# A change to a kernel

A Trainium2 kernel in raw Bass. Each change is traced through the code before it is run; then its result is given, and at the end why.

## The inputs

From the reference program:

~~~python
kernel_name = 'mk_flamingo_gated_d2_seqx_r4_3807a4'
~~~

The reference program's inputs, by name, type and shape:

~~~text
x: float32 [16, 256, 256]
ctx_1024: float32 [16, 256, 256]
g_xattn: float32 [2]
g_ffn: float32 [2]
L0_xattn_Wq: float32 [256, 256]
L0_xattn_bq: float32 [256]
L0_xattn_Wk: float32 [256, 256]
L0_xattn_bk: float32 [256]
L0_xattn_Wv: float32 [256, 256]
L0_xattn_bv: float32 [256]
L0_xattn_Wo: float32 [256, 256]
L0_xattn_bo: float32 [256]
L0_ffn_gate_w: float32 [8, 256]
L0_ffn_w1: float32 [8, 256, 896]
L0_ffn_w2: float32 [8, 896, 256]
L0_ffn_w3: float32 [8, 256, 896]
L1_xattn_Wq: float32 [256, 256]
L1_xattn_bq: float32 [256]
L1_xattn_Wk: float32 [256, 256]
L1_xattn_bk: float32 [256]
L1_xattn_Wv: float32 [256, 256]
L1_xattn_bv: float32 [256]
L1_xattn_Wo: float32 [256, 256]
L1_xattn_bo: float32 [256]
L1_ffn_router_weight: float32 [16, 256]
L1_ffn_e_bias: float32 [16]
L1_ffn_gate_w: float32 [16, 128, 256]
L1_ffn_up_w: float32 [16, 128, 256]
L1_ffn_down_w: float32 [16, 256, 128]
L1_ffn_sh_gate_w: float32 [256, 256]
L1_ffn_sh_up_w: float32 [256, 256]
L1_ffn_sh_down_w: float32 [256, 256]
~~~

## The kernel

This version passes the check below. Parts that the changes do not touch are left out, as marked.

~~~python
import math
from contextlib import ExitStack
import numpy as np
import concourse.bass as bass
from concourse import mybir
F32 = mybir.dt.float32
I32 = mybir.dt.int32
F16 = mybir.dt.float16
U32 = mybir.dt.uint32
ACT = mybir.ActivationFunctionType
ALU = mybir.AluOpType
AX = mybir.AxisListType
P = 128
D = 256
KT = D // P
B, S = 16, 256
TT = S // P
NT = B * TT
CAP = 80
RT = 8
RG = NT // RT
# ... lines 22 to 24 left out
G = H // GH
EPS = 1e-5
TILES1 = RT * 4 + 16
ROUTED = TILES1 * P
# ... lines 29 to 35 stand in the diff
GATHER_AT = {-3: (2, 3), -2: (4, 5), -1: (6, 7), 0: (8,), 1: (9,), 2: (10,), 3: (11,), 4: (12,), 5: (13,), 6: (14,), 7: (15,)}
COMBINE_AT = {-2: (2, 3), -1: (4, 5), 0: (6, 7), 1: (8,), 2: (9,), 3: (10,), 4: (11,), 5: (12,), 6: (13,), 7: (14,), 8: (15,)}
SCALE_AT = {-2: (1, 4, 6), 0: (2, 4, 6), 4: (3, 2, 3), 8: (4, 2, 3)}
def flamingo_kernel(nc, a, out):
    def sb(name, shape, dt):
        return nc.alloc_sbuf_tensor(name, shape, dt)
    sem = nc.alloc_semaphore
# ... lines 43 to 57 left out
    psum = nc.alloc_psum_tensor("ps", [P, 8, 512], F32)
    gidx = sb("gather_row", [P, NT, 2], U32)
    gw = sb("gather_weight", [P, NT, 2], F32)
# ... lines 61 to 76 left out
    routed = [nc.dram_tensor(f"routed{b}", (ROUTED, 2 * D), F16, kind="Internal").ap() for b in range(RG)]
# ... lines 78 to 96 left out
    got = [sem(f"g_gathered{u}") for u in range(NB)]
    combined, seq_stats = sem("g_combined"), sem("g_stats")
    in_scaled, scaled = sem("scale_chain_of_attention"), sem("scale_chain_of_experts")
    r_ready, zero_set = sem("r_constants_and_zeros"), sem("zero_set")
    xn_ready, x_hi, x_lo = sem("r_xn_ready"), sem("r_x_hi"), sem("r_x_lo")
# ... lines 102 to 159 left out
    def row_stats(dve, L, m):
        if L == 0:
            dve.wait_ge(x_loaded[m >= 2], 16 if m < 2 else 32)
        else:
            dve.wait_ge(combined, 4 * m + 4)
# ... lines 165 to 172 left out
    def scale_step(dve, L, group, k):
        first, end = SCALE_GROUPS[group]
        if L or group or k:
            dve.wait_ge(in_scaled, SCALE_STEPS * (len(SCALE_GROUPS) * L + group) + k)
        if k == 0:
            dve.wait_ge(seq_stats, 4 * (B * L + end))
        scale_ops(nc.vector, slice(first * TT, end * TT), k).then_inc(in_scaled, 1)
# ... lines 180 to 203 left out
    def route_normalise(act, L, q):
        act.wait_ge(scaled, PAIR_STEPS * (B // 2 * L + q // 2 + 1))
        if q >= 2:
            act.wait_ge(xT_done, B * L + q - 1)
            act.wait_ge(x_lo, B * L + q - 1)
# ... lines 209 to 220 left out
    def route_take(act, L, q, bank):
# ... lines 222 to 224 left out
        if q >= 4 and q % 4 == 0:
            act.wait_ge(lg_done, RG * L + q // 4)
# ... lines 227 to 234 left out
    def route_lower(pool, L, q):
        n, t0 = q // 4, q % 4 * TT
        pool.wait_ge(x_hi, B * L + q + 1)
        pool.tensor_tensor(row_halves[L][:, n % 3, t0:t0 + TT, 1, :], rows_xn[L][:, q % 2, :, :],
                           row_halves[L][:, n % 3, t0:t0 + TT, 0, :], ALU.subtract).then_inc(x_lo, 1)
# ... lines 240 to 317 left out
    def route_scatter(pool, n, j):
        if j == 0:
            pool.wait_ge(r_ready, R_READY)
            pool.wait_ge(idx_ready, n + 1)
            pool.wait_ge(x_lo, 4 * (n + 1))
# ... lines 323 to 325 left out
        pool.indirect_dma_start(disp, bass.IndirectOffsetOnAxis(ap=r_sidx[:, k, n * RT + t:n * RT + t + 1], axis=0),
                                r_xhl[:, n % 3, t, :, :].rearrange("p s d -> p (s d)").bitcast(F32), None,
                                bounds_check=E0 * ROWS0 - 1, oob_is_err=False).then_inc(sent[n % 2], 16)
# ... lines 329 to 331 left out
        last = pool.memset(qT2[:, :, :, :, DH:SLOT], 0.0)
# ... lines 333 to 345 left out
    def setup(v, kT2, qT2, half, later):
# ... lines 347 to 368 left out
        with nc.Block() as block:
            @block.sync
            def _(sp):
# ... lines 372 to 393 left out
                for first, end in ((2, 8), (8, 16)):
                    sp.dma_start(x[:, first * TT:end * TT, :], x_dram[:, first * TT:end * TT, :]).then_inc(x_loaded[1], 16)
# ... lines 396 to 503 left out
    r1_stack = ExitStack()
    E1, K1, NG = 16, 4, 4
    EG = E1 // NG
# ... lines 507 to 518 stand in the diff
                                ("filled", [P, RT], F32), ("tile_no", [P, TILES1], F32), ("digit", [P, QT], F32),
                                ("scores", [P, 2, RT, E1], F32), ("biased", [P, RT, E1], F32),
                                ("pair_max", [P, RT * NG, 2], F32), ("pair_min", [P, RT * NG, 2], F32),
                                ("g1", [P, RT * NG], F32), ("g2", [P, RT * NG], F32), ("g3", [P, RT * NG], F32),
                                ("above", [P, RT, NG, NG], F32), ("equal", [P, RT, NG, NG], F32), ("rank", [P, RT, NG], F32),
                                ("top", [P, RT, 8], F32), ("top_index", [P, RT, 8], U32), ("top_index_f", [P, RT, K1], F32),
                                ("one_hot", [P, RT, K1, E1], F32), ("chosen", [P, RT, E1], F32),
                                ("chosen16", [P, RT, E1], F16), ("picked", [P, RT, K1, E1], F32), ("weight", [P, RT, K1], F32),
# ... lines 527 to 530 left out
            r1[name] = r1_stack.enter_context(nc.sbuf_tensor("r1_" + name, shape, dt))
# ... lines 532 to 547 left out
    def route1_choose(dve, n, part):
        V = nc.vector
        s, sc, oh = r1["scores"][:, n % 2], r1["biased"], r1["one_hot"]
# ... lines 551 to 596 left out
    def route1_place(dve, n, part):
        V = nc.vector
        here = slice(n * RT, (n + 1) * RT)
        pos, tiles, end, first, erow = r1["positions"], r1["tiles"], r1["end"], r1["first"], r1["expert_row"]
# ... lines 601 to 606 left out
            link1(dve, V.tensor_tensor(r1["part"][:, :, :], r1["up_to"][:, :, :],
                                       tiles[:, :].unsqueeze(1).broadcast_to([P, E1, E1]), ALU.mult))
            link1(dve, V.tensor_reduce(end[:, :], r1["part"][:, :, :], AX.X, ALU.add))
# ... lines 610 to 637 left out
            link1(dve, V.tensor_scalar(r1["gather_weight"][:, here, :], tw[:, :, :], SCALE, gate[:, 3:4], ALU.mult, ALU.mult))
# ... lines 639 to 644 left out
    def route1_positions(pe, n, bank):
        pe.wait_ge(m1_ready, n + 1)
        mm, tri, msk = nc.tensor.matmul, r1["tri"], r1["chosen16"]
# ... lines 648 to 652 left out
        for t in range(RT):
            last = mm(psum[:, bank, 256:256 + E1], tri[:, 1, :], msk[:, t, :], start=t == 0, stop=t == RT - 1)
        return last
    def take_positions1(act, n, bank):
        if n:
            act.wait_ge(rows_ready, n)
        nc.scalar.activation(r1["positions"][:, :], psum[:, bank, 128:128 + RT * E1 + E1], ACT.Copy).then_inc(pos1_out, 1)
    def route1_scatter(pool, n, j, halves):
        t, k = j // K1, j % K1
# ... lines 662 to 667 stand in the diff
            return stack.enter_context(nc.sbuf_tensor(f"a{L}_{name}", shape, dt))
        causal_band = L == 1
        SPAN = 3 * P if causal_band else 2 * S
        xin = sb("ctx_in", [P, 2, TT, D], F32)
        xn = sb("xn", [P, 2, TT, D], F32)
        xT = sb("xT", [P, 2, KT, S], F16)
        cT = sb("cT", [P, 2, KT, S], F16)
# ... lines 675 to 679 left out
        K1 = sb("K1", [P, 4, G, S], F16)
# ... lines 681 to 690 left out
        if causal_band:
# ... lines 692 to 697 left out
            rows_xT[1] = sb("rows_xT32", [P, KT, RT * P], F32)
            row_halves[1] = r1["halves"]
# ... lines 700 to 706 stand in the diff
            pool.indirect_dma_start(yb[:, m % NB, t, k, :], None, expert_out,
                                    bass.IndirectOffsetOnAxis(ap=gidx[:, m * TT + t, k:k + 1], axis=0))\
                .then_inc(got[m % NB], 16)
        def combine(dve, m, k):
            if k == 0:
                dve.wait_ge(got[m % NB], 64 * (m // NB + 1))
            else:
                dve.wait_ge(combined, 4 * m + 2)
            for t in range(TT):
                xt = x[:, m * TT + t, :]
                nc.vector.scalar_tensor_tensor(xt, yb[:, m % NB, t, k, :], gw[:, m * TT + t, k:k + 1], xt,
                                               ALU.mult, ALU.add).then_inc(combined, 1)
# ... lines 719 to 746 left out
        def need(eng, name, m, k=0):
            if 0 <= m < B:
                value = (m if name in rope_only else B * L + m) * PER[name] + k + 1
                if waited_for.get((eng, name), 0) < value:
                    waited_for[eng, name] = value
                    eng.wait_ge(asem[name], value)
# ... lines 753 to 771 left out
        with nc.Block() as block:
            @block.sync
            def _(sp):
                def load(m):
                    need(sp, "tc", m - 2)
                    sp.dma_start(xin[:, m % 2, :, :], ctx_dram[m, :, :, :]).then_inc(ctx_in[m % 2], 16)
# ... lines 778 to 805 left out
                for i in range(-3, B):
# ... lines 807 to 820 left out
                    if i + 3 < B:
                        need(sp, "qh", i + 3)
                        need(sp, "ql", i + 3)
# ... lines 824 to 829 stand in the diff
                def input_transposes(m, bank, src, counter):
                    for c in range(KT):
                        for t in range(TT):
                            last = nc.tensor.transpose(psum[:, bank, c * S + t * P:c * S + (t + 1) * P],
                                                       src[:, m % 2, t, c * P:(c + 1) * P], ident32[:, :])
                    last.then_inc(asem[counter], 1)
                def project(t, bank, src, wt, bias, counter):
# ... lines 837 to 846 left out
                def scores_and_maxima(i, s):
# ... lines 848 to 868 left out
                    def score(kt, second):
# ... lines 870 to 877 left out
                        if kt == TT - 1 and second:
                            last.then_inc(asem["sc"], 1)
# ... lines 880 to 1019 left out
            def _(act):
# ... lines 1021 to 1027 left out
                def upper(dst, bank, counter):
                    A(dst, psum[:, bank, :].rearrange("p (c s) -> p c s", c=KT), ACT.Copy).then_inc(asem[counter], 1)
# ... lines 1030 to 1033 left out
                def take(m, k):
                    need(act, "av", m, 2 * k + 1)
                    need(act, "ot", m - 1, 1)
                    A(o[:, 2 * k:2 * k + 2, :], psum[:, 6, :].rearrange("p (g s) -> p g s", g=2), ACT.Copy)\
                     .then_inc(asem["take"], 1)
# ... lines 1039 to 1062 left out
                def route(i, s):
# ... lines 1064 to 1075 left out
                    if i % 4 == 0 and 0 <= n < 2 and s == 3 and L:
                        act.wait_ge(lg_done, RG + n + 1)
                        A(r1["scores"][:, n % 2, :, :], psum[:, 4, 0:RT * E1].rearrange("p (t e) -> p t e", e=E1), ACT.Exp,
                          scale=-1.0).then_inc(sg_ready, 1)
                    if L and s == 3 and i in ROUTE_PLACE and ROUTE_PLACE[i][0] < 2:
                        act.wait_ge(pos_done, RG + ROUTE_PLACE[i][0] + 1)
# ... lines 1082 to 1125 left out
            def _(pool):
# ... lines 1127 to 1139 left out
                def lower_q(m):
                    need(pool, "qh", m)
                    need_slots(pool, "q1", m - 1)
                    first = qT1[:, :, :, :].rearrange("p t h r -> p (t h) r")
                    pool.tensor_tensor(first[:, :, DH:SLOT], qf[:, :, :].rearrange("p t (h d) -> p (t h) d", d=DH),
                                       first[:, :, 0:DH], ALU.subtract).then_inc(asem["ql"], 1)
# ... lines 1146 to 1152 left out
                def route(i, s):
# ... lines 1154 to 1157 left out
                        route_scatter(pool, n, j + s // 2)
                    if L and i in ROUTE_SCATTER1:
                        n, j = ROUTE_SCATTER1[i]
# ... lines 1161 to 1166 stand in the diff
                        if 0 <= i < B and not causal_band:
                            mask(i, s)
                        route(i, s)
# ... lines 1170 to 1187 left out
            def _(dve):
# ... lines 1189 to 1208 left out
                def lower(dst, bank, hi, counter):
                    V.tensor_tensor(dst, psum[:, bank, :].rearrange("p (c s) -> p c s", c=KT), hi, ALU.subtract)\
                     .then_inc(asem[counter], 1)
# ... lines 1212 to 1228 left out
                def normalise(m, t):
                    heads = psum[:, 7, :].rearrange("p (h r) -> p h r", r=SLOT)
                    need(dve, "rd", m, t)
                    V.tensor_tensor(on[:, t, :].rearrange("p (h d) -> p h d", h=H), heads[:, :, 0:DH],
                                    rd[:, t, :].unsqueeze(2).broadcast_to([P, H, DH]), ALU.mult)\
                     .then_inc(asem["on"], 1)
# ... lines 1235 to 1247 left out
                for i in range(-3, B + 3):
                    for s in range(8):
                        x3, x1 = 0 <= i + 3 < B, 0 <= i + 1 < B
                        o1, o2, o3 = 0 <= i - 1 < B, 0 <= i - 2 < B, 0 <= i - 3 < B
                        if s == 3 and o2:
                            need(dve, "y", i - 2)
                            both = x[:, (i - 2) * TT:(i - 1) * TT, :]
# ... lines 1255 to 1315 left out
    x_in = [sem(f"f_x_in{u}") for u in range(3)]
# ... lines 1317 to 1319 left out
    w16 = nc.dram_tensor("experts_f16", (P, 2, 18, 768), F16, kind="Internal").ap()
    def moe0():
        FT = F0 // P
        CH = 256
# ... lines 1324 to 1330 left out
        XB, HB, YB = 3, 4, 2
        wl = w_load
        wh = fb("w_halves", [P, 2, 2, 3, WP0], F16)
# ... lines 1334 to 1338 left out
        ZR = 6
        PIECES = ROUTED // (P * ZR)
# ... lines 1341 to 1343 left out
        E1, WE1 = 18, 768
# ... lines 1345 to 1352 left out
        y_sent = [sem(f"m0f_y_sent{u}") for u in range(YB)]
        zeroed = sem("m0f_zeroed")
        LAST = STEPS * FT
        with nc.Block() as block:
            @block.sync
            def _(sp):
# ... lines 1359 to 1362 left out
                def load(q):
                    if q >= XB:
                        sp.wait_ge(h_done, (q - XB + 1) * FT)
                    if q < RG:
                        sp.wait_ge(sent[q % 2], 256 * (q // 2 + 1))
                    for t in range(CT):
                        r0 = q * CH + t * P
                        sp.dma_start_transpose(xT[:, q % XB, :, t * P:(t + 1) * P], disp[r0:r0 + P, :].bitcast(F16))\
                          .then_inc(x_in[q % XB], 16)
# ... lines 1372 to 1375 left out
                def store_next_layer(e):
                    sp.wait_ge(e_lo, e + 1)
                    sp.dma_start(w16[:, :, e, :], eh[:, e % 2, :, :]).then_inc(e_sent[e % 2], 16)
# ... lines 1379 to 1393 left out
            def _(pool):
# ... lines 1395 to 1403 left out
                for q in range(STEPS):
                    if q < RG * PIECES:
                        r0 = q % PIECES * P * ZR
# ... lines 1407 to 1409 left out
                    pool.dma_start(eo[q * CH:(q + 1) * CH, :].rearrange("(t p) d -> p t d", p=P), y[:, q % YB, :, :])\
                        .then_inc(y_sent[q % YB], 16)
                for u in range(YB):
                    pool.wait_ge(y_sent[u], 16 * (STEPS // YB))
                pool.wait_ge(zeroed, 16 * RG * PIECES)
            @block.tensor
            def _(pe):
                mm = nc.tensor.matmul
                def hidden(v):
                    q, f_ = v // FT, v % FT
                    u = q // NC % 2
                    if f_ == 0:
                        pe.wait_ge(x_in[q % XB], 16 * CT * (q // XB + 1))
# ... lines 1423 to 1434 left out
                def down(v):
# ... lines 1436 to 1440 left out
                    if f_ == 0 and q == 1:
                        pe.wait_ge(pos_read, 2 * RG)
# ... lines 1443 to 1460 left out
            def _(act):
                A = nc.scalar.activation
                def weights(e, m):
# ... lines 1464 to 1466 left out
                    A(wh[:, e % 2, 0, m, :], wl[:, m, :], ACT.Copy).then_inc(w_hi, 1)
# ... lines 1468 to 1482 left out
                for v in range(LAST):
# ... lines 1484 to 1488 left out
                    A(hsb[:, v % 2, :], psum[:, v % HB, 0:CH], ACT.Silu).then_inc(s_done, 1)
# ... lines 1490 to 1496 left out
            def _(dve):
# ... lines 1498 to 1502 left out
                def take(q):
                    dve.wait_ge(d_done, (q + 1) * FT)
                    if q >= YB:
                        dve.wait_ge(y_sent[q % YB], 16 * (q // YB))
                    bank = 4 + 2 * (q % 2)
                    V.tensor_copy(y[:, q % YB, :, :], psum[:, bank:bank + CT, 0:D]).then_inc(y_out, 1)
# ... lines 1509 to 1520 left out
                for v in range(LAST):
# ... lines 1522 to 1531 left out
                    if v % FT == 3 and v >= FT:
                        take(v // FT - 1)
                    if v % (NC * FT) in (FT, 2 * FT, 3 * FT) and v // (NC * FT) + 1 < E0:
                        weights(v // (NC * FT) + 1, v % (NC * FT) // FT - 1)
                take(STEPS - 1)
# ... lines 1537 to 1558 stand in the diff
            return r1["halves"][:, n] if n < 2 else later_halves[:, n - 2]
        hsb = sb("silu", [P, 2, CH], F32)
# ... lines 1561 to 1572 stand in the diff
        t_done, t_out = sem("m1_hidden_turned"), sem("m1_hiddenT_out")
        y_done, y_out, used = sem("m1_y_done"), sem("m1_y_out"), sem("m1_combined")
        y_sent = [sem(f"m1_y_sent{u}") for u in range(YB)]
        stored = sem("stored")
        H0 = CHUNKS0 * FT0
# ... lines 1578 to 1587 stand in the diff
        def unit_of_job(j, i):
            return 2 * j + i if j < JA else U1 + 2 * (j - JA) + i
        def last_unit(l):
            return 2 * l + 1 if l < L0 else U0 + l - L0 if l < L1 else U1 + 2 * (l - L1) + 1
        def gate_and_up(q):
            pair = psum[:, 2 * (q % 2):2 * (q % 2) + 2, :]
            if U0 <= q < U1:
                parts = pair.rearrange("p b (t m f) -> p (b t) m f", t=2, m=2)
                return parts[:, :, 0, :], parts[:, :, 1, :]
            return tuple(pair[:, m, :].rearrange("p (t f) -> p t f", t=QT) for m in range(2))
        def by_tile(t):
            return t.rearrange("p (t f) -> p t f", t=QT)
# ... lines 1600 to 1623 stand in the diff
                    sp.dma_start(eo[r // GROUPS][r0:r0 + CH, :].rearrange("(t p) d -> p t d", p=P), y[:, r % YB, :, :])\
                      .then_inc(y_sent[r % YB], 16)
                def finish(b):
                    sp.wait_ge(used, RT * K1 * (b + 1))
# ... lines 1628 to 1635 stand in the diff
                    if l < L1 + JB:
                        load(l)
                    if l >= LAG:
# ... lines 1639 to 1647 stand in the diff
            def _(pool):
                def scatter(b, first, end):
                    if first == 0:
                        pool.wait_ge(rows_ready, b + 1)
                        pool.wait_ge(x_lo, 2 * (b - 1))
                    for j in range(first, end):
                        route1_scatter(pool, b, j, halves(b))
                def gather(b, first, end):
                    if b == 0 and first == 0:
                        pool.wait_ge(x_lo, 4)
                        pool.wait_ge(lg_done, 2)
                    if first == 0:
                        for u in range(YB):
                            pool.wait_ge(y_sent[u], 16 * (b + 1) * GROUPS // YB)
                    for j in range(first, end):
                        t, k = j // K1, j % K1
                        nt = b * RT + t
                        if nt >= GB and k == 0:
                            pool.wait_ge(used, 2 * K1 * ((nt - GB) // 2 + 1))
                        pool.indirect_dma_start(
                            yb[:, nt % GB, k, :], None, eo[b],
                            bass.IndirectOffsetOnAxis(ap=rows[:, nt, k:k + 1], axis=0)).then_inc(got[nt % GB], 16)
# ... lines 1670 to 1680 stand in the diff
                mm = nc.tensor.matmul
                tr = nc.tensor.transpose
                in_bank4 = []
# ... lines 1684 to 1686 left out
                def round_of_xT(n, k):
                    half, c = k // 2, k % 2
                    pe.wait_ge(xn_ready, 2 * (n - 2) + half + 1)
                    bank4_free()
                    in_bank4.append((xT_out, 4 * (n - 2) + k + 1))
                    for t in range(QT):
                        last = tr(psum[:, 4, t * P:(t + 1) * P], xn[:, half * QT + t, c * P:(c + 1) * P], ident32[:, :])
                    last.then_inc(xT_done, 1)
                def router_logits(n):
                    pe.wait_ge(xT_out, 4 * (n - 1))
                    bank4_free()
                    in_bank4.append((sg_ready, n + 1))
                    route1_logits(pe, xT, 4).then_inc(lg_done, 1)
                def positions(n):
                    bank4_free()
                    in_bank4.append((pos1_out, n + 1))
                    route1_positions(pe, n, 4).then_inc(pos_done, 1)
                def rows_in(l):
                    pe.wait_ge(x_in[l % XB], X0[l % XB] + 16 * QT * (l // XB + 1))
                def shared_hidden(j, i):
                    q, l = unit_of_job(j, i), place_of_job(j)
                    rows_in(l)
                    pe.wait_ge(w_in[0], 16)
                    if q >= 2:
                        pe.wait_ge(g_done, H0 + q - 1)
                    for m in range(2):
                        k = 0
# ... lines 1714 to 1721 stand in the diff
                    for half in range(2):
                        if l:
                            pe.wait_ge(y_out, 2 * l - 1 + half)
                        for t in (2 * half, 2 * half + 1):
# ... lines 1726 to 1739 stand in the diff
                    packed = pe.value_load(te[0:1, r // GROUPS, r % GROUPS:r % GROUPS + 1])
                    return [pe.snap((packed >> (4 * t)) & (E1 - 1)) for t in range(QT)]
                def routed_hidden(r, half, experts):
                    q, l = U0 + r, L0 + r
# ... lines 1744 to 1746 left out
                    for t in (2 * half, 2 * half + 1):
                        k = 0
                        for d_ in range(KT):
                            for xs_, ws_ in ((0, 0), (0, 1), (1, 0)):
# ... lines 1751 to 1757 stand in the diff
                        last.then_inc(h_done, 1)
                def turn(r):
# ... lines 1760 to 1762 left out
                    for half in range(2):
                        for t in range(QT):
# ... lines 1765 to 1770 left out
                def routing_piece(r):
                    for n, r0 in PIECES_AT.items():
                        if 1 <= r - r0 <= 4:
                            round_of_xT(n, r - r0 - 1)
                        if r - r0 == 5:
                            router_logits(n)
                        if r - r0 == 8:
# ... lines 1778 to 1797 stand in the diff
                    routed_hidden(r, 0, experts[r])
                    routing_piece(r)
                    if r >= 2:
                        routed_down(r - 2, experts.pop(r - 2))
                    routed_hidden(r, 1, experts[r])
                    if r + 1 < NR:
# ... lines 1804 to 1824 stand in the diff
                def normalise(n, half):
                    if n == 2:
                        act.wait_ge(scaled, SCALED)
                    else:
                        act.wait_ge(xT_done, 2 * half + 2)
                        act.wait_ge(x_lo, half + 1)
                    for t in range(half * QT, (half + 1) * QT):
                        nt = n * RT + t
                        last = A(xn[:, t, :], x[:, nt, :], ACT.Identity, scale=rstd[:, nt:nt + 1], bias=nmr[:, nt:nt + 1])
                    last.then_inc(xn_ready, 1)
                def take(n, k):
                    half, c = k // 2, k % 2
                    if n > 2:
                        act.wait_ge(lg_done, 1)
                    act.wait_ge(xT_done, 4 * (n - 2) + k + 1)
                    A(xT[:, c, half * CH:(half + 1) * CH], psum[:, 4, :], ACT.Copy).then_inc(xT_out, 1)
                def upper(n, half):
                    t0 = half * QT
                    act.wait_ge(xn_ready, 2 * (n - 2) + half + 1)
                    A(halves(n)[:, t0:t0 + QT, 0, :], xn[:, t0:t0 + QT, :], ACT.Copy).then_inc(x_hi, 1)
                def score(n):
                    act.wait_ge(lg_done, n - 1)
                    A(r1["scores"][:, n % 2, :, :], psum[:, 4, 0:RT * E1].rearrange("p (t e) -> p t e", e=E1),
                      ACT.Sigmoid).then_inc(sg_ready, 1)
                def take_positions(n):
                    act.wait_ge(pos_done, n - 1)
                    take_positions1(act, n, 4)
                def silu(q):
                    act.wait_ge(h_done, H0 + q + 1)
                    if q >= 2:
                        act.wait_ge(g_done, H0 + q - 1)
                    A(by_tile(hsb[:, q % 2, :]), gate_and_up(q)[0], ACT.Silu).then_inc(s_done, 1)
                def upper_hidden(q):
                    act.wait_ge(g_done, H0 + q + 1)
                    if U0 <= q < U1:
                        if q >= U0 + 2:
                            act.wait_ge(t_done, q - U0 - 1)
                        A(hm[:, q % 2, 0, :], hp[:, q % 2, :], ACT.Copy).then_inc(hh, 1)
                    else:
                        l = q // 2 if q < U0 else L1 + (q - U1) // 2
                        if l:
                            act.wait_ge(y_done, 2 * l)
                        A(hT[:, q % 2, 0, :], hp[:, q % 2, :], ACT.Copy).then_inc(hh, 1)
                def evict(r):
                    for half in range(2):
                        act.wait_ge(y_done, 2 * (L0 + r) + half + 1)
                        if half == 0 and r >= YB:
                            act.wait_ge(y_sent[r % YB], 16 * (r // YB))
                        A(y[:, r % YB, 2 * half:2 * half + 2, :],
                          psum[:, 6 + half, :].rearrange("p (t d) -> p t d", d=D), ACT.Copy).then_inc(y_out, 1)
                def routing_before(r):
                    for n, r0 in PIECES_AT.items():
                        if 1 <= r - r0 <= 4:
                            take(n, r - r0 - 1)
                        if r - r0 == 5:
                            score(n)
                        if r - r0 == 8:
                            take_positions(n)
                def routing_behind(r):
                    for n, r0 in PIECES_AT.items():
                        if 0 <= r - r0 <= 1:
# ... lines 1886 to 1909 stand in the diff
                    if r:
                        upper_hidden(U0 + r - 1)
                    routing_before(r)
                    if r >= 2:
                        evict(r - 2)
                    routing_behind(r)
                silu(U1)
                silu(U1 + 1)
# ... lines 1918 to 1928 stand in the diff
                    upper_hidden(q + 1)
            @block.vector
            def _(dve):
                V = nc.vector
                def lower(n, half):
                    t0 = half * QT
                    dve.wait_ge(x_hi, 2 * (n - 2) + half + 1)
                    V.tensor_tensor(halves(n)[:, t0:t0 + QT, 1, :], xn[:, t0:t0 + QT, :], halves(n)[:, t0:t0 + QT, 0, :],
                                    ALU.subtract).then_inc(x_lo, 1)
# ... lines 1938 to 1948 left out
                def take_turned(r):
                    dve.wait_ge(t_done, r + 1)
                    dve.wait_ge(y_done, 2 * max(L0, L0 + r - 1))
                    V.tensor_copy(hT[:, r % 2, :, :], turned.rearrange("p (s n) -> p s n", s=2)).then_inc(t_out, 1)
                def combine(pair):
                    for t in range(2):
                        nt = 2 * pair + t
                        dve.wait_ge(got[nt % GB], GOT0 + 16 * K1 * (nt // GB + 1))
                    for k in range(K1):
                        for t in range(2):
                            nt = 2 * pair + t
                            V.scalar_tensor_tensor(x[:, nt, :], yb[:, nt % GB, k, :], gw[:, nt, k:k + 1], x[:, nt, :],
                                                   ALU.mult, ALU.add).then_inc(used, 1)
                        dve.wait_ge(used, 2 * K1 * pair + 2 * (k + 1))
                def add_job(j):
                    l = place_of_job(j)
                    for half in range(2):
                        dve.wait_ge(y_done, 2 * l + half + 1)
                        for t in (2 * half, 2 * half + 1):
                            nt = j * QT + t
                            last = V.scalar_tensor_tensor(x[:, nt, :], psum[:, 6 + half, (t % 2) * D:(t % 2 + 1) * D],
                                                          gate[:, 3:4], x[:, nt, :], ALU.mult, ALU.add)
                        last.then_inc(y_out, 1)
                    dve.wait_ge(y_out, 2 * (l + 1))
                def products_of_job(j):
                    product(unit_of_job(j, 0))
                    product(unit_of_job(j, 1))
                def lowers_of_job(j):
                    lower_hidden(unit_of_job(j, 0))
                    lower_hidden(unit_of_job(j, 1))
                def routing_piece(r):
                    for n, r0 in PIECES_AT.items():
# ... lines 1981 to 1985 left out
                        if r - r0 == 7:
                            route1_choose(dve, n, 2)
                            route1_choose(dve, n, 3)
                            route1_choose(dve, n, 4)
                        if r - r0 == 9:
                            route1_place(dve, n, 0)
                            route1_place(dve, n, 1)
                        if r - r0 == 10:
                            route1_place(dve, n, 2)
                        if r - r0 == 11:
# ... lines 1996 to 2022 stand in the diff
                    if r:
                        product(U0 + r - 1)
                        lower_hidden(U0 + r - 1)
                    routing_piece(r)
# ... lines 2027 to 2041 stand in the diff
    open_route1()
    attention(1)
# ... lines 2044 to 2088 left out
def _layout(inputs):
# ... lines 2090 to 2112 left out
    down = np.concatenate([i["L1_ffn_down_w"], i["L1_ffn_sh_down_w"].reshape(D, 2, P).transpose(1, 0, 2)])
# ... lines 2114 to 2127 left out
~~~

## The check

Each version is built for the chip and then run in the instruction-level simulator with its race detector on. The run must end, and the outputs must be finite and agree with the reference within bounds. A version can fail by a data race, a semaphore race, a deadlock, NaN or inf, wrong values, a read of memory that it has not written, or a refusal by the build. The simulator fills memory that was never written with NaN and refuses most reads of bytes that still belong to an earlier tile.

## Change 1, to the kernel above

~~~diff
--- before.py
+++ after.py
@@ -29,7 +29,7 @@
 EXPERT_ROWS = 8 * B * CAP
 NB = 4
 ROUTE_PLACE = {10: (0, 4), 14: (1, 4), 17: (2, 5)}
-ROUTE_SCATTER1 = {11: (0, 0), 12: (0, 8), 13: (0, 16), 14: (0, 24), 15: (1, 0), 16: (1, 8), 17: (1, 16), 18: (1, 24)}
+ROUTE_SCATTER1 = {11: (0, 0), 12: (0, 8), 13: (0, 16), 14: (0, 24), 15: (1, 0)}
 ROUTED_SEQS = (14, 8)
 ROUTE_SCATTER = {11: (0, 0), 12: (0, 4), 13: (0, 8), 14: (0, 12), 15: (1, 0), 16: (1, 4), 17: (1, 8)}
 SCALE_GROUPS = ((0, 2), (2, 4), (4, 8), (8, 12), (12, 16))
@@ -507,12 +507,13 @@
     QT = 4
     SCALE = 2.5
     GROUPS1 = TILES1 // QT
+    XB1, WE1, ROWS_T = 3, (2 * KT + 2) * P, 2 * KT * QT * P
     sg_ready, m1_ready, pos1_out = sem("r1_scores"), sem("r1_chosen"), sem("r1_positions_out")
     rows_ready, te_ready, r1_chain, ld1 = sem("r1_rows_ready"), sem("r1_tile_experts"), sem("r1_chain"), sem("r1_loaded")
     sent1 = [sem(f"r1_sent{b}") for b in range(RG)]
     r1 = {}
     def open_route1():
-        for name, shape, dt in (("halves", [P, 2, RT, 2, D], F16), ("gather_weight", [P, NT, K1], F32),
+        for name, shape, dt in (("space", [P, XB1 * ROWS_T + 2 * 2 * WE1], F16), ("halves", [P, 2, RT, 2, D], F16), ("gather_weight", [P, NT, K1], F32),
                                 ("routed_row", [P, NT, K1], U32), ("tile_expert", [P, RG, GROUPS1], I32),
                                 ("router", [P, KT, E1], F32), ("e_bias", [P, E1], F32), ("iota", [P, E1], F32),
                                 ("less", [P, NG, NG], F32), ("tri", [P, 2, P], F16), ("up_to", [P, E1, E1], F32),
@@ -662,6 +663,21 @@
         pool.indirect_dma_start(routed[n], bass.IndirectOffsetOnAxis(ap=r1["routed_row"][:, n * RT + t, k:k + 1], axis=0),
                                 halves[:, t, :, :].rearrange("p s d -> p (s d)"), None,
                                 bounds_check=ROUTED - 1, oob_is_err=False).then_inc(sent1[n], 16)
+    w1_in = [sem("m1_shared_weights_in"), sem("m1_routed_weights_in")]
+    def rows_of(place):
+        return r1["space"][:, place % XB1 * ROWS_T:(place % XB1 + 1) * ROWS_T].rearrange("p (a n) -> p a n", a=2 * KT)
+    def shared_weights():
+        return r1["space"][:, XB1 * ROWS_T:].rearrange("p (s e n) -> p s e n", s=2, e=2)
+    def turn_own_rows(sp, place, job, halves):
+        for t in range(QT):
+            sp.dma_start_transpose(rows_of(place)[:, :, t * P:(t + 1) * P],
+                                   halves[:, job % 2 * QT + t, :, :].rearrange("p s d -> p (s d)"))\
+              .then_inc(x_in[place % XB1], 16)
+    def turn_routed_rows(sp, place, r):
+        for t in range(QT):
+            r0 = (r % GROUPS1 * QT + t) * P
+            sp.dma_start_transpose(rows_of(place)[:, :, t * P:(t + 1) * P], routed[r // GROUPS1][r0:r0 + P, :])\
+              .then_inc(x_in[place % XB1], 16)
     def attention(L):
         stack = ExitStack()
         def sb(name, shape, dt):
@@ -700,7 +716,8 @@
         else:
             half = sb("half_above", [P, P], F32)
         if causal_band:
-            yb = sb("gathered", [P, NB, TT, 2, D], F32)
+            yb = r1["space"][:, 0:NB * TT * 2 * D * 2].bitcast(F32)\
+                .rearrange("p (n t k d) -> p n t k d", n=NB, t=TT, k=2)
         def gather(pool, m, t, k):
             if m >= NB and t == 0 and k == 0:
                 pool.wait_ge(combined, 4 * (m - NB + 1))
@@ -824,6 +841,14 @@
                         to_slots(i + 3, qT1, Q1, "q1")
                         if not causal_band:
                             slots_of_k(i + 3)
+                if causal_band:
+                    sp.wait_ge(combined, 4 * B)
+                    sp.dma_start(shared_weights(), w16[:, :, E1:E1 + 2, :]).then_inc(w1_in[0], 16)
+                    sp.wait_ge(x_lo, B + 4)
+                    for j in range(2):
+                        turn_own_rows(sp, j, j, r1["halves"][:, 0])
+                    sp.wait_ge(sent1[0], RT * 4 * 16)
+                    turn_routed_rows(sp, 2, 0)
             @block.tensor
             def _(pe):
                 mm = nc.tensor.matmul
@@ -1161,6 +1186,7 @@
                         if j + s == 0:
                             pool.wait_ge(rows_ready, n + 1)
                             pool.wait_ge(x_lo, B + 4 * (n + 1))
+                        need(pool, "sc", i, s)
                         route1_scatter(pool, n, j + s, r1["halves"][:, n])
                 for i in range(-3, B + 3):
                     for s in range(8):
@@ -1537,22 +1563,21 @@
         f.close()
         r0_stack.close()
     def moe1():
-        NE = E1 + 2
-        WE = (2 * KT + 2) * P
+        WE = WE1
         CH = QT * P
         TILES = TILES1
         ROWS = ROUTED
         GROUPS = GROUPS1
         NR = RG * GROUPS
-        JA, JB = 4, 4
+        JA, JB = 2, 6
         L0, U0 = JA, 2 * JA
         L1, U1 = L0 + NR, U0 + NR
-        XB, YB, GB = 3, 3, 4
+        XB, YB, GB = XB1, 3, 4
         eo = [nc.dram_tensor(f"routed_out{b}", (ROWS, D), F32, kind="Internal").ap() for b in range(RG)]
         stack = ExitStack()
         def sb(name, shape, dt):
             return stack.enter_context(nc.sbuf_tensor("m1_" + name, shape, dt))
-        wh = sb("w_halves", [P, 2, NE, WE], F16)
+        wh, ws = sb("w_halves", [P, 2, E1, WE], F16), shared_weights()
         later_halves = sb("x_halves", [P, 2, RT, 2, D], F16)
         gw, rows, te = r1["gather_weight"], r1["routed_row"], r1["tile_expert"]
         def halves(n):
@@ -1561,12 +1586,11 @@
         hp = sb("hidden", [P, 2, CH], F32)
         hm = sb("hidden_halves", [P, 2, 2, CH], F16)
         hT = sb("hiddenT", [P, 2, 2, CH], F16)
-        xd = sb("rowsT", [P, XB, 2 * KT, CH], F16)
         y = sb("y", [P, YB, QT, D], F32)
         with nc.sbuf_tensor("m1_xn", [P, RT, D], F32) as xn, nc.sbuf_tensor("m1_xT32", [P, KT, RT * P], F32) as xT:
             pass
         yb = sb("gathered", [P, GB, K1, D], F32)
-        w_in = [sem("m1_shared_weights_in"), sem("m1_routed_weights_in")]
+        w_in = w1_in
         xn_ready, xT_done, xT_out = sem("m1_xn_ready"), sem("m1_xT_done"), sem("m1_xT_out")
         x_hi, x_lo = sem("m1_x_hi"), sem("m1_x_lo")
         lg_done, pos_done = sem("m1_logits_done"), sem("m1_positions")
@@ -1578,10 +1602,12 @@
         X0 = [16 * 2 * len(range(u, CHUNKS0, XB)) for u in range(XB)]
         GOT0 = 64 * (B // NB)
         SCALED = 2 * PAIR_STEPS * (B // 2)
-        PIECES_AT = {3: 0}
+        PIECES_AT = {2: -3, 3: 7}
         PER_GROUP = 4
-        PACED = (("scatter", 2, 0), ("scatter", 3, 10), ("gather", 0, 18), ("gather", 1, 28), ("gather", 2, 40))
-        PAIR_AT = {21: 0, 23: 1, 25: 2, 27: 3, 31: 4, 33: 5, 35: 6, 37: 7, 43: 8, 45: 9, 47: 10, 48: 11}
+        PACED = (("scatter", 1, 0, 8, 32), ("scatter", 2, 9, 0, 32), ("gather", 0, 17, 0, 8), ("scatter", 3, 19, 0, 32),
+                 ("gather", 0, 27, 8, 32), ("gather", 1, 33, 0, 32), ("gather", 2, 41, 0, 28))
+        PAIR_AT = {20: 0, 30: 1, 32: 2, 34: 3, 36: 4, 38: 5, 40: 6, 42: 7, 44: 8, 46: 9, 48: 10}
+        COMBINE_BEHIND = {1: 11, 3: 12, 4: 13, 5: 14}
         turned = psum[:, 4, :].bitcast(F16)
         def place_of_job(j):
             return j if j < JA else L1 + j - JA
@@ -1600,24 +1626,20 @@
         with nc.Block() as block:
             @block.sync
             def _(sp):
-                sp.dma_start(wh[:, :, E1:NE, :], w16[:, :, E1:NE, :]).then_inc(w_in[0], 16)
                 def load(l):
                     u = l % XB
                     if l >= XB:
                         sp.wait_ge(h_done, H0 + last_unit(l - XB) + 1)
-                    for t in range(QT):
-                        if l < L0 or l >= L1:
-                            j = l if l < L0 else JA + l - L1
-                            if t == 0 and j >= JA:
-                                sp.wait_ge(x_lo, j - JA + 1)
-                            src = halves(j // 2)[:, j % 2 * QT + t, :, :].rearrange("p s d -> p (s d)")
-                        else:
-                            r = l - L0
-                            if t == 0 and r % GROUPS == 0:
-                                sp.wait_ge(sent1[r // GROUPS], RT * K1 * 16)
-                            r0 = (r % GROUPS * QT + t) * P
-                            src = routed[r // GROUPS][r0:r0 + P, :]
-                        sp.dma_start_transpose(xd[:, u, :, t * P:(t + 1) * P], src).then_inc(x_in[u], 16)
+                    if l >= L1:
+                        j = JA + l - L1
+                        if j >= 4:
+                            sp.wait_ge(x_lo, j - 3)
+                        turn_own_rows(sp, l, j, halves(j // 2))
+                    else:
+                        r = l - L0
+                        if r % GROUPS == 0:
+                            sp.wait_ge(sent1[r // GROUPS], RT * K1 * 16)
+                        turn_routed_rows(sp, l, r)
                 def store(r):
                     sp.wait_ge(y_out, 2 * (L0 + r + 1))
                     r0 = r % GROUPS * CH
@@ -1628,8 +1650,6 @@
                     sp.wait_ge(y_out, 2 * (place_of_job(2 * b + 1) + 1))
                     sp.dma_start(out_dram[:, b * RT:(b + 1) * RT, :], x[:, b * RT:(b + 1) * RT, :]).then_inc(stored, 16)
                 LAG = L0 + XB + 2
-                for l in range(XB):
-                    load(l)
                 for c in range(4):
                     sp.dma_start(wh[:, :, c * 4:(c + 1) * 4, :], w16[:, :, c * 4:(c + 1) * 4, :]).then_inc(w_in[1], 16)
                 for l in range(XB, NR + LAG):
@@ -1639,9 +1659,7 @@
                         store(l - LAG)
                     if l == 35:
                         finish(0)
-                    if l == 45:
-                        finish(1)
-                for b in range(2, RG):
+                for b in range(1, RG):
                     finish(b)
                 sp.wait_ge(stored, 16 * RG)
             @block.gpsimd
@@ -1670,11 +1688,12 @@
                 OPS = RT * K1
                 for r in range(NR):
                     pool.wait_ge(h_done, H0 + U0 + r)
-                    for what, b, begin in PACED:
-                        first, end = (r - begin) * PER_GROUP, (r - begin + 1) * PER_GROUP
-                        if 0 <= first < OPS:
+                    for what, b, begin, first, end in PACED:
+                        j = first + (r - begin) * PER_GROUP
+                        if first <= j < end:
                             what_of = scatter if what == "scatter" else gather
-                            what_of(b, first, min(end, OPS))
+                            what_of(b, j, min(j + PER_GROUP, end))
+                gather(2, 28, OPS)
                 gather(3, 0, OPS)
             @block.tensor
             def _(pe):
@@ -1714,8 +1733,8 @@
                         for d_ in range(KT):
                             for ws_, xs_ in ((0, 0), (0, 1), (1, 0)):
                                 w0 = (m * KT + d_) * P
-                                last = mm(psum[:, 2 * i + m, :], wh[:, ws_, E1 + i, w0:w0 + P],
-                                          xd[:, l % XB, xs_ * KT + d_, :], start=k == 0, stop=k == 5)
+                                last = mm(psum[:, 2 * i + m, :], ws[:, ws_, i, w0:w0 + P],
+                                          rows_of(l)[:, xs_ * KT + d_, :], start=k == 0, stop=k == 5)
                                 k += 1
                     last.then_inc(h_done, 1)
                 def down(l, products):
@@ -1726,14 +1745,15 @@
                             k, total = 0, 3 * len(products)
                             for u, experts in products:
                                 for hs_, ws_ in ((0, 0), (0, 1), (1, 0)):
-                                    w2 = wh[:, ws_, bass.ds(experts[t], 1), 2 * KT * P:WE].rearrange("p a n -> p (a n)")
+                                    w2 = ws[:, ws_, experts[t], 2 * KT * P:WE] if isinstance(experts[t], int) else \
+                                        wh[:, ws_, bass.ds(experts[t], 1), 2 * KT * P:WE].rearrange("p a n -> p (a n)")
                                     last = mm(psum[:, 6 + half, (t % 2) * D:(t % 2 + 1) * D],
                                               hT[:, u, hs_, t * P:(t + 1) * P], w2, start=k == 0, stop=k == total - 1)
                                     k += 1
                         last.then_inc(y_done, 1)
                 def shared_down(j):
                     pe.wait_ge(hl, H0 + unit_of_job(j, 1) + 1)
-                    down(place_of_job(j), [(i, [E1 + i] * QT) for i in range(2)])
+                    down(place_of_job(j), [(i, [i] * QT) for i in range(2)])
                 def experts_of(r):
                     if r % GROUPS == 0 and r // GROUPS >= 2:
                         pe.wait_ge(te_ready, r // GROUPS + 1)
@@ -1751,7 +1771,7 @@
                                 both = wh[:, ws_, bass.ds(experts[t], 1), 0:2 * KT * P]\
                                     .rearrange("p a (m c n) -> p (a m) c n", m=2, c=KT)[:, :, d_, :]
                                 last = mm(psum[:, 2 * (q % 2) + half, t % 2 * 2 * P:(t % 2 + 1) * 2 * P],
-                                          xd[:, l % XB, xs_ * KT + d_, t * P:(t + 1) * P], both,
+                                          rows_of(l)[:, xs_ * KT + d_, t * P:(t + 1) * P], both,
                                           start=k == 0, stop=k == 5)
                                 k += 1
                     if half:
@@ -1778,20 +1798,12 @@
                             positions(n)
                 shared_hidden(0, 0)
                 shared_hidden(0, 1)
-                for k in range(4):
-                    round_of_xT(2, k)
-                router_logits(2)
+                routing_piece(-2)
+                shared_hidden(1, 0)
+                routing_piece(-1)
+                shared_hidden(1, 1)
                 shared_down(0)
-                shared_hidden(1, 0)
-                shared_hidden(1, 1)
                 shared_down(1)
-                shared_hidden(2, 0)
-                shared_hidden(2, 1)
-                positions(2)
-                shared_down(2)
-                shared_hidden(3, 0)
-                shared_hidden(3, 1)
-                shared_down(3)
                 pe.wait_ge(w_in[1], 64)
                 experts = {0: experts_of(0)}
                 for r in range(NR):
@@ -1804,21 +1816,19 @@
                         experts[r + 1] = experts_of(r + 1)
                     if r >= 1:
                         turn(r - 1)
-                shared_hidden(4, 0)
+                shared_hidden(JA, 0)
                 routed_down(NR - 2, experts[NR - 2])
-                shared_hidden(4, 1)
+                shared_hidden(JA, 1)
                 turn(NR - 1)
-                shared_hidden(5, 0)
+                shared_hidden(JA + 1, 0)
                 routed_down(NR - 1, experts[NR - 1])
-                shared_hidden(5, 1)
-                shared_down(4)
-                shared_hidden(6, 0)
-                shared_hidden(6, 1)
-                shared_down(5)
-                shared_hidden(7, 0)
-                shared_hidden(7, 1)
-                shared_down(6)
-                shared_down(7)
+                shared_hidden(JA + 1, 1)
+                shared_down(JA)
+                for j in range(JA + 2, JA + JB):
+                    shared_hidden(j, 0)
+                    shared_hidden(j, 1)
+                    shared_down(j - 1)
+                shared_down(JA + JB - 1)
             @block.scalar
             def _(act):
                 A = nc.scalar.activation
@@ -1886,24 +1896,19 @@
                             normalise(n, r - r0)
                         if 2 <= r - r0 <= 3:
                             upper(n, r - r0 - 2)
-                normalise(2, 0)
-                normalise(2, 1)
                 silu(0)
                 silu(1)
-                for k in range(4):
-                    take(2, k)
-                upper(2, 0)
-                upper(2, 1)
-                score(2)
                 upper_hidden(0)
                 upper_hidden(1)
-                for j in (1, 2, 3):
-                    for i in range(2):
-                        silu(2 * j + i)
-                    if j == 2:
-                        take_positions(2)
-                    for i in range(2):
-                        upper_hidden(2 * j + i)
+                routing_behind(-3)
+                routing_behind(-2)
+                silu(2)
+                routing_before(-2)
+                routing_behind(-1)
+                silu(3)
+                routing_before(-1)
+                upper_hidden(2)
+                upper_hidden(3)
                 for r in range(NR + 1):
                     if r:
                         silu(U0 + r - 1)
@@ -1918,11 +1923,7 @@
                 evict(NR - 1)
                 upper_hidden(U1)
                 upper_hidden(U1 + 1)
-                silu(U1 + 2)
-                silu(U1 + 3)
-                upper_hidden(U1 + 2)
-                upper_hidden(U1 + 3)
-                for q in (U1 + 4, U1 + 6):
+                for q in range(U1 + 2, U1 + 2 * JB, 2):
                     silu(q)
                     silu(q + 1)
                     upper_hidden(q)
@@ -1996,27 +1997,11 @@
                             route1_place(dve, n, 3)
                             route1_place(dve, n, 4)
                 products_of_job(0)
-                lower(2, 0)
-                lower(2, 1)
                 lowers_of_job(0)
-                for part in range(3):
-                    route1_choose(dve, 2, part)
                 products_of_job(1)
                 add_job(0)
                 lowers_of_job(1)
-                for part in range(3, 5):
-                    route1_choose(dve, 2, part)
                 add_job(1)
-                products_of_job(2)
-                lowers_of_job(2)
-                for part in range(2):
-                    route1_place(dve, 2, part)
-                add_job(2)
-                products_of_job(3)
-                lowers_of_job(3)
-                for part in range(2, 5):
-                    route1_place(dve, 2, part)
-                add_job(3)
                 for r in range(NR + 1):
                     if r >= 2:
                         take_turned(r - 2)
@@ -2027,15 +2012,16 @@
                     if r in PAIR_AT:
                         combine(PAIR_AT[r])
                 take_turned(NR - 1)
-                products_of_job(4)
-                lowers_of_job(4)
-                for j in (5, 6, 7):
+                products_of_job(JA)
+                lowers_of_job(JA)
+                for j in range(JA + 1, JA + JB):
                     products_of_job(j)
                     add_job(j - 1)
                     lowers_of_job(j)
-                add_job(7)
-                for pair in range(12, 16):
-                    combine(pair)
+                    if j - JA in COMBINE_BEHIND:
+                        combine(COMBINE_BEHIND[j - JA])
+                add_job(JA + JB - 1)
+                combine(15)
         stack.close()
     attention(0)
     moe0()
~~~

### Trace

1. Hunks in order.
   - Tables: `ROUTE_SCATTER1` stops at i=15, so group 1 scatters only j 0..7 in attention.
   - `r1["space"]` is new; it holds three row places and the shared weights. Helpers `rows_of`, `shared_weights`, `turn_own_rows`, `turn_routed_rows` and semaphores `w1_in` are new.
   - attention(1): `yb` is a view of `space`. An SP tail preloads weights and places 0..2. The pool gains `need(pool, "sc", i, s)`.
   - moe1: JA, JB become 2, 6. `xd` goes and `wh` shrinks. `PIECES_AT`, `PACED`, `PAIR_AT` and `COMBINE_BEHIND` change. The SP load loop loses its first XB loads and `finish(1)`. PE, ACT and DVE sequences are reordered.

2. Space and aliasing. `ROWS_T` = 2·2·4·128 = 2048 and `WE1` = 6·128 = 768, so `space` has 3·2048 + 4·768 = 9216 F16, or 18432 bytes. `yb` takes 4·2·2·256·2 = 8192 F16, so it overlaps all three places and part of the weights. Can the preload overwrite rows still being combined? SP does `sp.wait_ge(combined, 4 * B)` = 64. Each sequence adds 2 (tiles) · 2 (k) = 4 to `combined`, so 64 means every read is finished, and each combine had waited on `got` first. In moe1, `space` adds 18432 bytes, while `xd` (12288) and two experts of `wh` (6144) go, so the net is zero. Attention(1) grows by 2048 bytes; the full total cannot be formed.

3. Preload sources. `x_lo >= B + 4` covers sequences 0..3 of layer 1, which are `halves[:, 0]`; `route_lower` waited on `x_hi`, so both halves are written. `sent1[0]` = 8·4·16 = 512, and i=11..14 send 32 scatters of 16 each. Transposes come from SP only, one stream. `x_in` is assigned before attention runs. That `w16` was fully stored in moe0 rests on left-out lines; moe1's own loads carry no wait either, so the order must come from before its block.

4. `need(pool, "sc", i, s)`: could the pool hold up the scores it waits for? At i=11..15 the scatter is the only routing shown for the pool, and scores i need `ql` of i, produced in an earlier iteration. `PER["sc"]` is not printed; eight steps s per sequence fit it. No cycle shows.

5. Routing pieces. n=2 has r0=-3: ACT normalises at -3, -2, takes at -2..1, uppers at -1 and 0. PE rounds run at -2, -1, 0, 1, logits at 2, positions at 5. PE round 1 needs bank 4 freed by `take(2, 0)`, which follows `silu(2)`; that needs `shared_hidden(1, 0)`, issued between the rounds. It closes. The DVE calls `routing_piece` only from r=0 (offset 3); the offset of `lower` is in left-out lines.

6. Scatters. TILES1 = 48, GROUPS = 12, NR = 48. Group 1 runs j=8..31 at r=0..5, and `sent1[1]` reaches 128 + 384 = 512 before the load of r=12. Group 2 finishes at r=16 for r=24, and group 3 at r=26 for r=36. All are ahead of use.

7. Gathers. Tile nt from 2 to 22 is gathered at r = 25+nt, and pair p from 1 to 10 is combined at r = 28+2p. Pair 1 (r=30) needs tile 3 (r=28). Tile 22 (r=47) needs pair 9 (r=46). The overlay of `yb` on `xn`/`xT` is held by `x_lo` 4 and `lg_done` 2, met around r=12, before r=17.

8. `finish(0)` at l=35 waits `used` 32, i.e. combine(3) at DVE r=34. That needs unit r=33 (place 35, loaded just before) and tile 7 (pool r=32). `evict(31)` needs store(28), issued at l=35 before `finish(0)`. `evict(32)` needs store(29), issued after, but ACT issues `silu` and `upper_hidden` of r=33 before `evict(32)`, so the DVE gets through.

9. The SP load loop by number. `L0 = JA` = 2, so `LAG = L0 + XB + 2` = 2+3+2 = 7. The loop is `for l in range(XB, NR + LAG)` = range(3, 55), so l runs 3..54. First trip l=3: load(3) is r=1, waiting `h_done` H0+2. Middle l=26: load of r=24 and store(19). Last l=54: `if l < L1 + JB` with L1 = 2+48 = 50 gives 54 < 56, so load(54), job j = 2+54-50 = 6, then store(47).

10. Which places must be loaded? Jobs 2..7 sit at `L1 + j - JA` = 50..55, so job 7 is at place 55. Does another line load place 55? The old loop had L0=4, LAG=9, range to 57 and L1+JB = 56, so l=55 was included. Now the loop ends at 54. After it come only `for b in range(1, RG): finish(b)` and the wait on `stored`. The preload in attention covers places 0, 1, 2. No call loads 55.

11. The consumer. PE runs `for j in range(JA + 2, JA + JB)`, j=4..7. For j=7, `shared_hidden(7, 0)` calls `rows_in(55)`: `x_in[1] >= X0[1] + 16*4*(55//3 + 1)` = X0[1] + 64·19. Places of residue 1 that are loaded are 1, 4, ..., 52, which is 18, giving X0[1] + 64·18. The wait is short by 64 and no later increment of `x_in[1]` exists.

12. Consequence. PE stops before job 7's matmuls. ACT stops at `silu` of job 7's units on `h_done`; the DVE stops in `products_of_job(7)`. `finish(3)` on SP then waits for `y_out` of job 7 and `used` 128, neither of which comes.

13. Remaining: `load(54)` waits `h_done` of place 51 (job 3), and store(47) follows, so gather(3) gets its `y_sent`. `COMBINE_BEHIND` pairs 11..14 match their gathers. `experts[t]` as an int indexes the two shared experts in `ws`, legal shapes.

14. Weighing: the missing load(55) is certain on every schedule. The unseen offset of `lower` could only bring another hang. No race or unwritten read was found before it. The forecast is a hang, with the PE waiting on `x_in[1]` for place 55.

Verdict before the run: it deadlocks (chance of passing: 3 in 100).

### Result

The version deadlocked.

~~~text
DeadlockException: Deadlock detected!
simulate(): machine quiescent with 5 timeline(s) still parked — deadlock:
  Core 0: PE is stuck at I-36676 (EventSemaphore, just before kernel.py:1736): f_x_in1 (Sem212) is 1568 and must be >= 1632. Everything found on this core that adds to it has run; SP I-25281 (DmaTransposeAnt, kernel.py:673) is the last in program order.
  Core 0: DVE is stuck at I-38330 (EventSemaphore, just before kernel.py:1943): f_silu (Sem215) is 342 and must be >= 343. ACT I-37425 (Activation, kernel.py:1866) would add 1, but comes 1 instruction after I-37424, where ACT is stuck; 1 more instruction would add to it.
  Core 0: PL is stuck at I-38395 (EventSemaphore, just after kernel.py:1685): barrier_Pool_Activation_PE_DVE_SP_gather (Sem96) is 0 and must be >= 4. ACT I-38386 (Drain, just after kernel.py:1877) would add 1, but comes 9 instructions after I-37424, where ACT is stuck; 3 more instructions would add to it.
  Core 0: SP is stuck at I-25307 (EventSemaphore, just before kernel.py:1651): m1_combined (Sem243) is 112 and must be >= 128. DVE I-38348 (TensorScalarPtr, kernel.py:1961) would add 1, but comes 12 instructions after I-38330, where DVE is stuck; 15 more instructions would add to it.
  Core 0: ACT is stuck at I-37424 (EventSemaphore, just before kernel.py:1866): f_h_done (Sem214) is 342 and must be >= 343. PE I-36688 (Matmult, kernel.py:1736) would add 1, but comes 12 instructions after I-36676, where PE is stuck; 1 more instruction would add to it.
~~~

## Trying a fix

Steps 9 to 11 found this fault. `f_x_in1` at 1568 is X0[1] + 64·18 with X0[1] = 416; the PE's 1632 asks for the nineteenth load, place 55. The ACT, DVE, SP and PL lines follow from that missing `load(55)`.

~~~diff
--- before.py
+++ after.py
@@ -1660,4 +1660,6 @@
                     if l == 35:
                         finish(0)
+                for l in range(NR + LAG, L1 + JB):
+                    load(l)
                 for b in range(1, RG):
                     finish(b)
~~~

The added loop covers only place 55, before any `finish` that needs job 7. Its `load` waits for place 52 (job 4) and for `x_lo` 4, neither of which depends on job 7. `LAG` stays, so stores keep their order around `finish(0)`, and no space is added. The remaining risk is a wrong value or a late race that the hang hid; most of the kernel has already run. Chance of passing: 88 in 100.

The patched version passed the check.

The run confirms that one more load lets the kernel end with values within the bounds and no race reported; the patched version was not run on a chip. The patch cures the fault: it issues the missing transposes and changes no wait or bound. No part of the change is given up, and the later fault that the forecast allowed for did not appear.

## Why change 1 failed

The rule that decides comes from the code: a loop that interleaves loads with lagged stores must run to the larger of the two ends, or the loads and stores that it leaves must be issued elsewhere, as the patch does, and a wait is met only if issued increments reach its value. `LAG = L0 + XB + 2` depends on `L0 = JA`, while `L1 + JB` stays 56. Before the change `NR + LAG` was 57, which covered the last load by one trip. The transposes are absent from the program, so a chip would hang too (not run there).

The trace in hindsight. The forecast was right, and steps 9 to 11 decided it. Step 12's chain through ACT, DVE and SP agrees with the parked instructions. Step 3 (the store of `w16`), step 4 (`PER["sc"]`, and where the pool calls `lower_q`) and step 5 (where the DVE calls `lower`) rested on left-out lines, and step 14's claim that the unseen offset "could only bring another hang" was a guess. The failing run reached job 7 with no earlier stop, and the patched version passed with these parts unchanged, which settles those doubts for the simulator.

To carry over. When a loop interleaves loads with lagged stores and a change alters the counts behind its bound, recompute the last trip and compare the last place loaded with the last place the consumer waits for.
